# A change to a kernel

A Trainium2 kernel in raw Bass. Each change is traced through the code before it is run; then its result is given, and at the end why.

## The inputs

From the reference program:

~~~python
kernel_name = 'mk_xattn_ffn_d1_seqx_r4_7ac368'
~~~

The reference program's inputs, by name, type and shape:

~~~text
x: float32 [16, 256, 256]
ctx_1024: float32 [16, 256, 256]
mask_1x1xSxS2_ik0: int32 [1, 1, 256, 256]
L0_xattn_Wq_w: float32 [256, 256]
L0_xattn_Wq_b: float32 [256]
L0_xattn_Wk_w: float32 [256, 256]
L0_xattn_Wk_b: float32 [256]
L0_xattn_Wv_w: float32 [256, 256]
L0_xattn_Wv_b: float32 [256]
L0_xattn_Wo_w: float32 [256, 256]
L0_xattn_Wo_b: float32 [256]
L0_ffn_gate_w: float32 [8, 256]
L0_ffn_experts_gate_up: float32 [8, 704, 256]
L0_ffn_experts_down: float32 [8, 256, 352]
L0_ffn_shared_gate_w: float32 [704, 256]
L0_ffn_shared_up_w: float32 [704, 256]
L0_ffn_shared_down_w: float32 [256, 704]
L0_ffn_shared_expert_gate_w: float32 [1, 256]
~~~

## The kernel

This version passes the check below. Parts that the changes do not touch are left out, as marked.

~~~python
import concourse.bass as bass
from concourse import mybir
from contextlib import ExitStack
FP32 = mybir.dt.float32
# ... lines 5 to 10 stand in the diff
P = 128
D = 256
NB = 16
SEQ = 256
TOK = NB * SEQ
NT = TOK // P
TT = SEQ // P
DC = D // P
H = 16
DK = D // H
NP = H // 2
HG = 4
NE = 8
INTER = 352
NX = NE + 2
IC = [128, 128, 96]
FW = 2 * DC * INTER + len(IC) * D
UP0 = DC * INTER
DOWN0 = 2 * DC * INTER
ROWS = 48
EPS = 1e-5
MASKED = 2.0 ** 30
SCALE = DK ** -0.5
# ... lines 34 to 41 stand in the diff
        xr = sb(life, "xr", [P, NT, D], FP32)
        fwh = sb(life, "fwh", [P, NE, FW], FP16)
        fwl = sb(life, "fwl", [P, NE, FW], FP16)
        ident = sb(life, "ident", [P, P], FP32)
# ... lines 46 to 52 stand in the diff
        t = lambda n, s, d: sb(here, n, s, d)
        pt = lambda n, s: here.enter_context(nc.psum_tensor(n, s, FP32))
        WA = 3 * DC * D + HG * D
        aw32 = t("aw32", [P, 2176], FP32)
        awh = t("awh", [P, WA], FP16)
        awl = t("awl", [P, WA], FP16)
        bhl = t("bhl", [33, 4 * D], FP16)
        ones33 = t("ones33", [33, SEQ], FP16)
        any33 = t("any33", [33, SEQ], FP16)
        identb = t("identb", [P, P], BF16)
# ... lines 63 to 68 left out
        mv = [t(f"mv{i}", [P, TT, 2], FP32) for i in range(2)]
        ve = [t(f"ve{i}", [P, TT], FP32) for i in range(2)]
        rstd = [t(f"rstd{i}", [P, TT], FP32) for i in range(2)]
# ... lines 72 to 96 left out
        s_x = [sem(f"s_x{i}") for i in range(8)]
        s_c = [sem(f"s_c{i}") for i in range(2)]
        s_aw = sem("s_aw"); s_bias = sem("s_bias"); s_mi = sem("s_mi"); s_id = sem("s_id")
        s_fw = sem("s_fw"); s_fwd = sem("s_fwd"); s_wo = sem("s_wo")
        s_awh = sem("s_awh"); s_awl = sem("s_awl")
        s_const = sem("s_const")
        s_bh = sem("s_bh"); s_bl = sem("s_bl")
        s_idb = sem("s_idb")
        s_nz = sem("s_nz"); s_mbf = sem("s_mbf"); s_mbq = sem("s_mbq"); s_mbT = sem("s_mbT"); s_mbk = sem("s_mbk")
        s_anyb = sem("s_anyb"); s_any33 = sem("s_any33")
        s_stat = sem("s_stat"); s_pow = sem("s_pow"); s_xn = sem("s_xn")
        s_xt = sem("s_xt"); s_ct = sem("s_ct")
        s_xh = sem("s_xh"); s_xl = sem("s_xl"); s_ch = sem("s_ch"); s_cl = sem("s_cl")
        s_q = sem("s_q"); s_k = sem("s_k"); s_v = sem("s_v")
        s_qh = sem("s_qh"); s_ql = sem("s_ql"); s_kh = sem("s_kh"); s_kl = sem("s_kl"); s_vx = sem("s_vx")
        s_qw = sem("s_qw"); s_kw = sem("s_kw")
        s_qk = [sem(f"s_qk{i}") for i in range(3)]
        s_s = sem("s_s"); s_mx = sem("s_mx"); s_mt = sem("s_mt"); s_nm = sem("s_nm"); s_mw = sem("s_mw")
        s_mr = [sem(f"s_mr{i}") for i in range(3)]
        s_st = sem("s_st"); s_e = sem("s_e"); s_pv = sem("s_pv")
        s_n = sem("s_n"); s_onh = sem("s_onh"); s_onl = sem("s_onl")
        s_o = sem("s_o"); s_res = sem("s_res")
        s_free = [sem(f"s_free{i}") for i in range(2)]
        s_dch = sem("s_dch"); s_pch = sem("s_pch"); s_ach = sem("s_ach")
# ... lines 121 to 143 left out
        def _(eng):
            eng.dma_start(ident[:, :], ident_in).then_inc(s_id, 16)
            eng.dma_start(mi[:, :, :], mask.rearrange("(t p) k -> p t k", p=P)).then_inc(s_mi, 16)
            eng.dma_start(aw32[:, 0:3 * DC * D], w_in).then_inc(s_aw, 16)
# ... lines 148 to 153 left out
            eng.dma_start(xr[:, 0:4, :], xv[:, 0:4, :]).then_inc(s_x[0], 16)
            load_c(0)
            eng.dma_start(b32[0:1, :], bias_in).then_inc(s_bias, 16)
            eng.dma_start(b32[32:33, :], bias_in).then_inc(s_bias, 16)
            load_c(1)
            for n in range(1, 8):
                eng.dma_start(xr[:, 4 * n:4 * n + 4, :], xv[:, 4 * n:4 * n + 4, :]).then_inc(s_x[n], 16)
            eng.wait_ge(s_awh, 1)
            eng.wait_ge(s_awl, 1)
            eng.dma_start(aw32[:, 0:HG * D], w_o).then_inc(s_wo, 16)
            for i in range(ITER):
                if 0 < i <= NE:
                    eng.wait_ge(s_awl, 1 + i)
                    eng.dma_start(aw32[:, :], ffn_in[i - 1, :, :]).then_inc(s_fw, 16)
                b = i - 2
                if 0 <= b < NB:
                    eng.wait_ge(s_nm, b + 1)
                    eng.dma_start(m_scratch[b, :, :], nm[:, :]).then_inc(s_mw, 16)
# ... lines 172 to 176 left out
                if i < NB:
# ... lines 178 to 185 left out
                    for what, dst, s_w, parts in ((0, qs[i % 3], s_qw, (0, 0, 1)), (1, ks[i % 3], s_kw, (0, 1, 0))):
                        eng.wait_ge(s_w, 16 * (i + 1))
                        for hh in range(2):
                            for n, part in enumerate(parts):
                                row = 64 * hh + 16 * n
                                src = qk_scratch[i, what, part, hh, :, :].rearrange("(p d) t -> d p t", d=DK)
                                eng.dma_start(dst[row:row + DK, :, :], src).then_inc(s_qk[i % 3], 16)
        @block.gpsimd
        def _(eng):
            chain = [0]
            def link(ins):
                chain[0] += 1
                ins.then_inc(s_pch, 1)
                eng.wait_ge(s_pch, chain[0])
# ... lines 200 to 312 left out
        def _(eng):
            chain = [0]
            def link(ins):
                chain[0] += 1
                ins.then_inc(s_dch, 1)
                eng.wait_ge(s_dch, chain[0])
# ... lines 319 to 354 left out
            for i in range(ITER):
                for u in range(8):
# ... lines 357 to 392 left out
                    if pv and pv[1] % 4 == 3:
                        b, part = pv[0], pv[1] // 4
# ... lines 395 to 404 left out
        def _(eng):
            mm = eng.matmul
            def scores(b, n):
# ... lines 408 to 413 left out
                for pp in range(2):
                    for hh in range(2):
                        rows = slice(64 * hh, 64 * hh + ROWS)
                        at = (2 * hh + pp) * SEQ
# ... lines 418 to 420 left out
            def scores_t(b, n):
# ... lines 422 to 427 left out
                for pp in range(2):
                    for hh in range(2):
                        rows = slice(64 * hh, 64 * hh + ROWS + 1)
                        at = (2 * hh + pp) * SEQ
# ... lines 432 to 445 left out
            def transposes(kind, b, src):
                wait_bank(eng, (kind, b))
                o = bank((kind, b))
                for dc in range(DC):
                    for tt in range(TT):
                        at = dc * SEQ + tt * P
                        last = eng.transpose(o[:, at:at + P], src[:, tt, dc * P:(dc + 1) * P], ident[:, :])
                return last
            def project(kind, b, w0, srcT, ones, bias):
                wait_bank(eng, (kind, b))
                o = bank((kind, b))
                for hh in range(2):
                    oo = o[:, hh * SEQ:(hh + 1) * SEQ]
                    mm(oo, bhl[:, bias * D + hh * P:bias * D + (hh + 1) * P], ones, start=True, stop=False)
                    for dc in range(DC):
                        at = w0 + dc * D + hh * P
# ... lines 462 to 468 left out
            for kt in range(TT):
                for qt in range(TT):
                    at = kt * SEQ + qt * P
# ... lines 472 to 479 left out
            for i in range(ITER):
                for u in range(8):
# ... lines 482 to 486 left out
                    if 0 <= b < NB:
# ... lines 488 to 522 left out
                        elif kind == "v":
                            wait_bank(eng, (kind, b))
                            for tt in range(TT):
                                o = bank((kind, b))[:, tt * D:(tt + 1) * D]
                                mm(o, ones33[:, 0:P], bhl[:, 2 * D:3 * D], start=True, stop=False)
                                for dc in range(DC):
                                    for wl, xl in TERMS:
                                        w = (awh, awl)[wl]
                                        at = dc * SEQ + tt * P
                                        last = mm(o, cT[xl][:, at:at + P], w[:, WV + dc * D:WV + (dc + 1) * D],
                                                  start=False, stop=dc == DC - 1 and xl == 1)
                            last.then_inc(s_v, 1)
                    if st:
# ... lines 536 to 594 stand in the diff
                    eng.wait_ge(f_hn, k - 1)
                eng.tensor_scalar(ve[:, :], mv[k % 2][:, :, 1], EPS, None, ALU.add).then_inc(f_pch, 1)
# ... lines 597 to 635 stand in the diff
            def link(ins):
                chain[0] += 1
                ins.then_inc(f_dch, 1)
                eng.wait_ge(f_dch, chain[0])
            eng.wait_ge(f_gh, 1)
            eng.tensor_tensor(gl[:, :, :], g32[:, :, :], gh[:, :, :], ALU.subtract).then_inc(f_gl, 1)
            def stats(k):
                for j in range(BT):
                    last = eng.bn_stats(st6[:, j, :], xr[:, BT * k + j, :])
                link(last)
                for j in range(BT):
                    last = eng.bn_aggr(mv[k % 2][:, j, :], st6[:, j, :])
# ... lines 648 to 672 stand in the diff
            eng.tensor_tensor(ex[:, :, 0:NE], lg[:, :, 0:NE], b8(m8[:, :]), ALU.subtract).then_inc(f_sub, 1)
            eng.wait_ge(f_ex, 2)
            link(eng.tensor_reduce(den[:, :], ex[:, :, 0:NE], axis=AX.X, op=ALU.add))
# ... lines 676 to 699 stand in the diff
                    if j % 2 == 0:
                        eng.wait_ge(f_dn, 2 * n + j // 2 + 1)
                    if j == 0 and n:
# ... lines 703 to 712 stand in the diff
                    eng.wait_ge(f_ud, k + 1)
# ... lines 714 to 784 stand in the diff
           L0_xattn_Wv_w, L0_xattn_Wv_b, L0_xattn_Wo_w, L0_xattn_Wo_b, L0_ffn_gate_w, L0_ffn_experts_gate_up,
           L0_ffn_experts_down, L0_ffn_shared_gate_w, L0_ffn_shared_up_w, L0_ffn_shared_down_w,
           L0_ffn_shared_expert_gate_w):
    import numpy as np
    import concourse.bacc as bacc
    from concourse.bass_utils import run_bass_kernel_spmd
    a = np.asarray
    halves = np.concatenate([np.arange(h * DK, (h + 1) * DK) for hh in range(2) for h in range(hh, H, 2)])
    def rows(w):
        return a(w).reshape(DC, P, -1).transpose(1, 0, 2).reshape(P, -1)
    w_in = np.concatenate([rows(a(L0_xattn_Wq_w)[:, halves]), rows(a(L0_xattn_Wk_w)[:, halves]), rows(L0_xattn_Wv_w)], 1)
    bias = np.concatenate([a(L0_xattn_Wq_b)[halves], a(L0_xattn_Wk_b)[halves], a(L0_xattn_Wv_b), a(L0_xattn_Wo_b)])[None]
    w_o = np.zeros((HG, 4, 32, D), np.float32)
    w_o[:, :, 0:DK] = a(L0_xattn_Wo_w).reshape(HG, 4, DK, D)
    w_o = w_o.reshape(HG, P, D).transpose(1, 0, 2).reshape(P, HG * D)
    gate = np.concatenate([a(L0_ffn_experts_gate_up)[:, :INTER], a(L0_ffn_shared_gate_w).reshape(2, INTER, D)])
    up = np.concatenate([a(L0_ffn_experts_gate_up)[:, INTER:], a(L0_ffn_shared_up_w).reshape(2, INTER, D)])
    down = np.concatenate([a(L0_ffn_experts_down), a(L0_ffn_shared_down_w).reshape(D, 2, INTER).transpose(1, 0, 2)])
    ffn_w = np.zeros((NX, P, FW), np.float32)
    for e in range(NX):
        ffn_w[e, :, 0:UP0] = rows(gate[e].T)
        ffn_w[e, :, UP0:DOWN0] = rows(up[e].T)
        padded = np.zeros((len(IC) * P, D), np.float32)
# ... lines 808 to 817 stand in the diff
    d = {k: nc.dram_tensor(k, v.shape, mybir.dt.from_np(v.dtype), kind="ExternalInput").ap() for k, v in arrays.items()}
# ... lines 819 to 825 stand in the diff
~~~

## The check

Each version is built for the chip and then run in the instruction-level simulator with its race detector on. The run must end, and the outputs must be finite and agree with the reference within bounds. A version can fail by a data race, a semaphore race, a deadlock, NaN or inf, wrong values, a read of memory that it has not written, or a refusal by the build. The simulator fills memory that was never written with NaN and refuses most reads of bytes that still belong to an earlier tile. The race detector takes semaphore waits and drains, with what follows from them, as order. Queue order serves between TensorE's matmuls and transposes, except in the row-tile case below; on another engine it does not order a compute instruction's write after an earlier compute instruction's read, whatever the distance. It also counts as data races, when nothing orders them, two engines on one PSUM bank and 32-partition quadrant, reads included; two matmuls from different row tiles of one tiling mode into one bank and quadrant; and two Pool instructions in which different Q7 cores both read or both write the same 16 partitions, the cores being counted from each operand's start partition. A wait on an engine's compute instruction covers its earlier compute instructions. Most reads of SBUF or PSUM bytes last written under another tensor's name are refused, padding included.

## Change 1, to the kernel above

~~~diff
--- before.py
+++ after.py
@@ -5,6 +5,7 @@
 FP16 = mybir.dt.float16
 BF16 = mybir.dt.bfloat16
 INT32 = mybir.dt.int32
+UINT32 = mybir.dt.uint32
 ALU = mybir.AluOpType
 ACT = mybir.ActivationFunctionType
 AX = mybir.AxisListType
@@ -34,8 +35,11 @@
 BLK = 512
 NBLK = TOK // BLK
 BT = BLK // P
+TOPK = 2
+NTILE = TOPK * TOK // P + NE - 1
 TERMS = ((0, 0), (1, 0), (0, 1))
-def block_kernel(nc, x, ctx, mask, w_in, bias_in, w_o, ffn_in, gate_in, ident_in, out, qk_scratch, m_scratch):
+def block_kernel(nc, x, ctx, mask, w_in, bias_in, w_o, ffn_in, gate_in, ident_in, consts_in, out, qk_scratch, m_scratch,
+                 sorted_rows, sorted_out):
     with ExitStack() as life:
         sb = lambda stack, n, s, t: stack.enter_context(nc.sbuf_tensor(n, s, t))
         sem = lambda n: life.enter_context(nc.semaphore(n))
@@ -46,7 +50,7 @@
         neghalf = sb(life, "neghalf", [P, BT], FP32)
         attention(nc, sb, sem, life, xr, fwh, fwl, ident, neghalf,
                   x, ctx, mask, w_in, bias_in, w_o, ffn_in, ident_in, qk_scratch, m_scratch)
-        ffn(nc, sb, sem, life, xr, fwh, fwl, ident, neghalf, ffn_in, gate_in, out)
+        ffn(nc, sb, sem, life, xr, fwh, fwl, ident, neghalf, ffn_in, gate_in, consts_in, sorted_rows, sorted_out, out)
 def attention(nc, sb, sem, life, xr, fwh, fwl, ident, neghalf,
               x, ctx, mask, w_in, bias_in, w_o, ffn_in, ident_in, qk_scratch, m_scratch):
     with ExitStack() as here:
@@ -536,59 +540,116 @@
                         scores_t(*st)
                     if pv and pv[1] % 2 == 1:
                         values(pv[0], pv[1] // 2)
-def ffn(nc, sb, sem, life, xr, fwh, fwl, ident, neghalf, ffn_in, gate_in, out):
+def ffn(nc, sb, sem, life, xr, fwh, fwl, ident, neghalf, ffn_in, gate_in, consts_in, sorted_rows, sorted_out, out):
     NG = NE + 1
     with ExitStack() as here:
         t = lambda n, s, d: sb(here, n, s, d)
         pt = lambda n, s: here.enter_context(nc.psum_tensor(n, s, FP32))
-        w32 = t("w32", [P, 2, FW], FP32)
+        NGB = 4
+        staged = t("staged", [P, FW], FP32)
+        w32 = staged
+        ya = [staged[:, 2 * D * i:2 * D * (i + 1)].rearrange("p (j d) -> p j d", j=2) for i in range(NGB)]
         swh = t("swh", [P, 2, FW], FP16)
         swl = t("swl", [P, 2, FW], FP16)
         g32 = t("g32", [P, DC, NG], FP32)
         gh = t("gh", [P, DC, NG], FP16)
         gl = t("gl", [P, DC, NG], FP16)
+        consts = t("consts", [P, 2 * P + NT + NTILE], FP32)
+        identh = t("identh", [P, P], FP16)
+        below = consts[:, 0:P]
+        ones = consts[:, P:2 * P]
+        tile_starts = consts[:, 2 * P:2 * P + NT]
+        tile_ids = consts[:, 2 * P + NT:]
         st6 = t("f_st6", [P, BT, 6], FP32)
         mv = [t(f"f_mv{i}", [P, BT, 2], FP32) for i in range(2)]
         ve = t("f_ve", [P, BT], FP32)
         rstd = [t(f"f_rstd{i}", [P, BT], FP32) for i in range(2)]
         hn = t("hn", [P, BT, D], FP32)
-        hT = [t("hTh", [P, NBLK, DC, BLK], FP16), t("hTl", [P, NBLK, DC, BLK], FP16)]
+        hrow = t("hrow", [P, NT, 2 * D], FP16)
+        hT = [t("hTh", [P, 2, DC, BLK], FP16), t("hTl", [P, 2, DC, BLK], FP16)]
         lg = t("lg", [P, NT, NG], FP32)
         ex = t("ex", [P, NT, NG], FP32)
         m8 = t("m8", [P, NT], FP32)
         den = t("den", [P, NT], FP32)
-        cmp_ = t("cmp_", [P, NT, NE, NE], FP32)
+        cmp_ = hn[:, :, :].rearrange("p a b -> p (a b)")
         rank = t("rank", [P, NT, NE], FP32)
-        rank2 = t("rank2", [P, NT, NE], FP32)
-        wt = t("wt", [P, NT, NX], FP32)
-        gs = [t(f"gs{i}", [P, BLK], FP32) for i in range(2)]
+        chosen = [t(f"chosen{i}", [P, NT, NE], FP32) for i in range(2)]
+        sel = t("sel", [P, NT, NE], FP32)
+        scan = [t(f"scan{i}", [P, NT, NE], FP32) for i in range(2)]
+        ends = [t(f"ends{i}", [P, NE], FP32) for i in range(2)]
+        ntl = t("ntl", [P, NE], FP32)
+        emapf = t("emapf", [1, NTILE], FP32)
+        emap = t("emap", [1, NTILE], INT32)
+        slotf = t("slotf", [P, 2, NT], FP32)
+        slot = t("slot", [P, 2, NT], UINT32)
+        wsel = t("wsel", [P, 2, NT], FP32)
+        gs = [hn[:, 2 * i:2 * i + 2, :].rearrange("p a b -> p (a b)") for i in range(2)]
         hf = [t(f"hf{i}", [P, BLK], FP32) for i in range(2)]
         hh = [t(f"hh{i}", [P, 3, BLK], FP16) for i in range(2)]
         hl = [t(f"hl{i}", [P, 3, BLK], FP16) for i in range(2)]
+        xg = [t(f"xg{i}", [P, 2 * D], FP16) for i in range(3)]
+        xgT = [t(f"xgT{i}", [P, 2, DC, P], FP16) for i in range(2)]
+        ys = [t(f"ys{i}", [P, D], FP32) for i in range(3)]
         ps_g = [pt(f"ps_g{i}", [P, BLK]) for i in range(2)]
         ps_u = [pt(f"ps_u{i}", [P, BLK]) for i in range(2)]
         ps_d = [pt(f"ps_d{i}", [P, 2 * D]) for i in range(4)]
-        f_sw = sem("f_sw"); f_swh = sem("f_swh"); f_swl = sem("f_swl"); f_g = sem("f_g"); f_gh = sem("f_gh"); f_gl = sem("f_gl")
+        half_of = lambda ps: ps[:, :].bitcast(FP16)
+        f_sw = sem("f_sw"); f_swh = sem("f_swh"); f_swl = sem("f_swl"); f_g = sem("f_g"); f_gh = sem("f_gh")
+        f_gl = sem("f_gl"); f_c = sem("f_c"); f_idh = sem("f_idh")
         f_stat = sem("f_stat"); f_pow = sem("f_pow"); f_hn = sem("f_hn"); f_t = sem("f_t")
+        f_rh = sem("f_rh"); f_rl = sem("f_rl")
         f_h = sem("f_h"); f_l = sem("f_l"); f_lg = sem("f_lg"); f_lgc = sem("f_lgc")
-        f_sub = sem("f_sub"); f_ex = sem("f_ex"); f_w = sem("f_w")
+        f_sub = sem("f_sub"); f_ex = sem("f_ex"); f_sel = sem("f_sel"); f_cnt = sem("f_cnt"); f_slot = sem("f_slot")
+        f_emap = sem("f_emap"); f_w = sem("f_w")
         f_gd = sem("f_gd"); f_ud = sem("f_ud"); f_si = sem("f_si"); f_hf = sem("f_hf"); f_hh = sem("f_hh")
         f_hl = sem("f_hl"); f_dn = sem("f_dn"); f_acc = sem("f_acc"); f_out = sem("f_out")
         f_dch = sem("f_dch"); f_pch = sem("f_pch")
-        steps = [(blk, e) for blk in range(NBLK) for e in range(NX)]
+        f_zero = sem("f_zero"); f_zs = sem("f_zs"); f_sc = sem("f_sc")
+        r_x = [sem(f"r_x{i}") for i in range(3)]
+        r_t = sem("r_t"); r_tx = sem("r_tx"); r_g = sem("r_g"); r_u = sem("r_u"); r_si = sem("r_si"); r_hf = sem("r_hf")
+        r_ht = sem("r_ht"); r_hh = sem("r_hh"); r_hl = sem("r_hl"); r_y = sem("r_y"); r_ys = sem("r_ys")
+        r_pad = sem("r_pad"); f_bt = sem("f_bt"); f_bh = sem("f_bh"); f_bl = sem("f_bl")
+        r_st = [sem(f"r_st{i}") for i in range(3)]
+        r_ga = [sem(f"r_ga{i}") for i in range(NGB)]
+        r_add = sem("r_add")
+        HB = NBLK // 2
+        steps = [(blk, e) for blk in range(NBLK) for e in range(2)]
+        half_steps = len(steps) // 2
         NC = len(IC)
         block = here.enter_context(nc.Block())
         @block.sync
         def _(eng):
-            eng.dma_start(w32[:, :, :], ffn_in[NE:NX, :, :].rearrange("e p w -> p e w")).then_inc(f_sw, 16)
             eng.dma_start(g32[:, :, :], gate_in.rearrange("(c p) e -> p c e", p=P)).then_inc(f_g, 16)
+            eng.dma_start(consts[:, :], consts_in).then_inc(f_c, 16)
+            for e in range(2):
+                if e:
+                    eng.wait_ge(f_swl, e)
+                eng.dma_start(w32[:, :], ffn_in[NE + e, :, :]).then_inc(f_sw, 16)
+            eng.wait_ge(f_zero, 1)
+            eng.dma_start(sorted_rows.rearrange("(n p) w -> p n w", p=P),
+                          xg[0][:, :].unsqueeze(1).broadcast_to([P, NTILE, 2 * D])).then_inc(f_zs, 16)
+            def load(k):
+                if k == 0:
+                    eng.wait_ge(f_sc, 16 * 2 * NT)
+                if k >= 3:
+                    eng.wait_ge(r_t, k - 2)
+                eng.dma_start(xg[k % 3][:, :], sorted_rows[k * P:(k + 1) * P, :]).then_inc(r_x[k % 3], 16)
+            load(0)
+            load(1)
+            for k in range(NTILE):
+                if k + 2 < NTILE:
+                    load(k + 2)
+                eng.wait_ge(r_ys, k + 1)
+                eng.dma_start(sorted_out[k * P:(k + 1) * P, :], ys[k % 3][:, :]).then_inc(r_st[k % 3], 16)
             ov = out.rearrange("(n p) d -> p n d", p=P)
             for blk in range(NBLK):
-                eng.wait_ge(f_acc, NX * 2 * (blk + 1))
+                eng.wait_ge(r_add, BT * (blk + 1))
+                eng.wait_ge(f_acc, 4 * (blk + 1))
                 eng.dma_start(ov[:, BT * blk:BT * (blk + 1), :], xr[:, BT * blk:BT * (blk + 1), :]).then_inc(f_out, 16)
             eng.wait_ge(f_out, 16 * NBLK)
         @block.gpsimd
         def _(eng):
+            eng.memset(xg[0][:, :], 0.0).then_inc(f_zero, 1)
             for k in range(NBLK):
                 eng.wait_ge(f_stat, k + 1)
                 if k >= 2:
@@ -597,39 +658,91 @@
                 eng.wait_ge(f_pch, k + 1)
                 eng.tensor_tensor(rstd[k % 2][:, :], ve[:, :], neghalf[:, :], ALU.pow).then_inc(f_pow, 1)
                 eng.wait_ge(f_pow, k + 1)
-            eng.wait_ge(f_sw, 16)
-            eng.tensor_copy(swh[:, :, :], w32[:, :, :]).then_inc(f_swh, 1)
-            eng.wait_ge(f_swh, 1)
-            eng.tensor_tensor(swl[:, :, :], w32[:, :, :], swh[:, :, :], ALU.subtract).then_inc(f_swl, 1)
-            for n, (blk, e) in enumerate(steps):
-                for c, m in enumerate(IC):
-                    k = NC * n + c
-                    eng.wait_ge(f_hf, k + 1)
-                    if n >= 2:
-                        eng.wait_ge(f_dn, 2 * (n - 1))
-                    eng.tensor_copy(hh[n % 2][0:m, c, :], hf[k % 2][0:m, :]).then_inc(f_hh, 1)
-                    eng.wait_ge(f_hh, k + 1)
-                    eng.tensor_tensor(hl[n % 2][0:m, c, :], hf[k % 2][0:m, :], hh[n % 2][0:m, c, :],
-                                      ALU.subtract).then_inc(f_hl, 1)
+                if k < 2:
+                    eng.wait_ge(f_swh, k + 1)
+                    eng.tensor_tensor(swl[:, k, :], w32[:, :], swh[:, k, :], ALU.subtract).then_inc(f_swl, 1)
+            eng.wait_ge(f_zs, 16)
+            eng.wait_ge(f_slot, 2)
+            eng.wait_ge(f_rl, NBLK)
+            eng.wait_ge(f_rh, NBLK)
+            for n in range(NT):
+                for j in range(2):
+                    eng.indirect_dma_start(sorted_rows, bass.IndirectOffsetOnAxis(slot[:, j, n:n + 1], 0),
+                                           hrow[:, n, :], None).then_inc(f_sc, 16)
+            for i in range(3):
+                eng.wait_ge(r_st[i], 16 * len(range(i, NTILE, 3)))
+            for n in range(NT):
+                if n >= NGB:
+                    eng.wait_ge(r_add, n - NGB + 1)
+                for j in range(2):
+                    eng.indirect_dma_start(ya[n % NGB][:, j, :], None, sorted_out,
+                                           bass.IndirectOffsetOnAxis(slot[:, j, n:n + 1], 0)).then_inc(r_ga[n % NGB], 16)
         @block.scalar
         def _(eng):
             eng.wait_ge(f_g, 16)
             eng.activation(gh[:, :, :], g32[:, :, :], ACT.Copy).then_inc(f_gh, 1)
+            eng.activation(identh[:, :], ident[:, :], ACT.Copy).then_inc(f_idh, 1)
             for k in range(NBLK):
+                if k < 2:
+                    eng.wait_ge(f_sw, 16 * (k + 1))
+                    eng.activation(swh[:, k, :], w32[:, :], ACT.Copy).then_inc(f_swh, 1)
+                eng.wait_ge(f_hn, k + 1)
+                eng.activation(hrow[:, BT * k:BT * (k + 1), 0:D], hn[:, :, :], ACT.Copy).then_inc(f_rh, 1)
                 eng.wait_ge(f_t, k + 1)
-                for dc in range(DC):
-                    last = eng.activation(hT[0][:, k, dc, :], (ps_g[0], ps_u[0])[dc][:, :], ACT.Copy)
-                    last.then_inc(f_h, 1)
+                if k >= 2:
+                    eng.wait_ge(f_lg, k - 1)
+                eng.activation(hT[0][:, k % 2, :, :], half_of(ps_g[k % 2]).rearrange("p (c t) -> p c t", c=DC),
+                               ACT.Copy).then_inc(f_h, 1)
             eng.wait_ge(f_sub, 1)
             eng.activation(ex[:, :, 0:NE], ex[:, :, 0:NE], ACT.Exp).then_inc(f_ex, 1)
             eng.activation(ex[:, :, NE:NG], lg[:, :, NE:NG], ACT.Exp, scale=-1.0).then_inc(f_ex, 1)
-            for n, (blk, e) in enumerate(steps):
+            def shared(n):
                 for c, m in enumerate(IC):
                     k = NC * n + c
                     eng.wait_ge(f_gd, k + 1)
                     if k >= 2:
                         eng.wait_ge(f_hf, k - 1)
                     eng.activation(gs[k % 2][0:m, :], ps_g[k % 2][0:m, :], ACT.Silu).then_inc(f_si, 1)
+                    eng.wait_ge(f_hf, k + 1)
+                    if n >= 2:
+                        eng.wait_ge(f_dn, 2 * (n - 1))
+                    eng.activation(hh[n % 2][0:m, c, :], hf[k % 2][0:m, :], ACT.Copy).then_inc(f_hh, 1)
+            def block_T(blk):
+                eng.wait_ge(f_bt, blk + 1)
+                eng.activation(hT[0][:, blk % 2, :, :], half_of(ps_d[2]).rearrange("p (c t) -> p c t", c=DC),
+                               ACT.Copy).then_inc(f_bh, 1)
+            block_T(0)
+            for n in range(half_steps):
+                shared(n)
+                if n % 2 and n + 1 < half_steps:
+                    block_T((n + 1) // 2)
+            for k in range(NTILE + 2):
+                if k < NTILE:
+                    eng.wait_ge(r_g, k + 1)
+                    if k >= 2:
+                        eng.wait_ge(r_hf, k - 1)
+                    else:
+                        eng.wait_ge(f_hf, NC * half_steps)
+                    eng.activation(gs[k % 2][:, 0:INTER], ps_g[k % 2][:, 0:INTER], ACT.Silu).then_inc(r_si, 1)
+                if 0 <= k - 1 < NTILE:
+                    eng.wait_ge(r_ht, k)
+                    if k - 1 >= 2:
+                        eng.wait_ge(r_y, k - 2)
+                    else:
+                        eng.wait_ge(f_dn, 2 * half_steps)
+                    eng.activation(hh[(k - 1) % 2][:, :, 0:P],
+                                   ps_d[1 + (k - 1) % 2][:, 0:3 * P].rearrange("p (c t) -> p c t", c=3),
+                                   ACT.Copy).then_inc(r_hh, 1)
+                if 0 <= k - 2 < NTILE:
+                    eng.wait_ge(r_y, k - 1)
+                    if k - 2 >= 3:
+                        eng.wait_ge(r_st[(k - 2) % 3], 16 * ((k - 2) // 3))
+                    eng.activation(ys[(k - 2) % 3][:, :], ps_d[3][:, 0:D], ACT.Copy).then_inc(r_ys, 1)
+            block_T(HB)
+            for n in range(half_steps, len(steps)):
+                shared(n)
+                if n % 2 and n + 1 < len(steps):
+                    block_T((n + 1) // 2)
         @block.vector
         def _(eng):
             chain = [0]
@@ -648,25 +761,33 @@
                 last.then_inc(f_stat, 1)
                 eng.wait_ge(f_stat, k + 1)
             stats(0)
-            for k in range(NBLK):
+            for k in range(NBLK + 1):
                 if k + 1 < NBLK:
                     stats(k + 1)
-                eng.wait_ge(f_pow, k + 1)
+                if k < NBLK:
+                    eng.wait_ge(f_pow, k + 1)
+                    if k:
+                        eng.wait_ge(f_rh, k)
+                        eng.wait_ge(f_rl, k)
+                    for j in range(BT):
+                        last = eng.tensor_scalar(hn[:, j, :], xr[:, BT * k + j, :], mv[k % 2][:, j, 0:1],
+                                                 rstd[k % 2][:, j:j + 1], ALU.subtract, ALU.mult)
+                    last.then_inc(f_hn, 1)
+                    eng.wait_ge(f_hn, k + 1)
+                    eng.wait_ge(f_rh, k + 1)
+                    eng.tensor_tensor(hrow[:, BT * k:BT * (k + 1), D:2 * D], hn[:, :, :],
+                                      hrow[:, BT * k:BT * (k + 1), 0:D], ALU.subtract).then_inc(f_rl, 1)
                 if k:
-                    eng.wait_ge(f_t, k)
-                for j in range(BT):
-                    last = eng.tensor_scalar(hn[:, j, :], xr[:, BT * k + j, :], mv[k % 2][:, j, 0:1],
-                                             rstd[k % 2][:, j:j + 1], ALU.subtract, ALU.mult)
-                last.then_inc(f_hn, 1)
-                eng.wait_ge(f_hn, k + 1)
-                eng.wait_ge(f_h, 2 * k + 2)
-                for dc in range(DC):
-                    last = eng.tensor_tensor(hT[1][:, k, dc, :], (ps_g[0], ps_u[0])[dc][:, :], hT[0][:, k, dc, :],
-                                             ALU.subtract)
-                last.then_inc(f_l, 1)
-                eng.wait_ge(f_lg, k + 1)
-                eng.tensor_copy(lg[:, BT * k:BT * k + BT, :],
-                                ps_d[0][:, 0:16 * BT].rearrange("p (j c) -> p j c", c=16)[:, :, 0:NG]).then_inc(f_lgc, 1)
+                    b = k - 1
+                    eng.wait_ge(f_t, b + 1)
+                    if b >= 2:
+                        eng.wait_ge(f_lg, b - 1)
+                    eng.tensor_copy(hT[1][:, b % 2, :, :],
+                                    half_of(ps_u[b % 2]).rearrange("p (c t) -> p c t", c=DC)).then_inc(f_l, 1)
+                    eng.wait_ge(f_lg, b + 1)
+                    eng.tensor_copy(lg[:, BT * b:BT * b + BT, :],
+                                    ps_d[b % 2][:, 0:16 * BT].rearrange("p (j c) -> p j c", c=16)[:, :, 0:NG])\
+                        .then_inc(f_lgc, 1)
             eng.wait_ge(f_lgc, NBLK)
             link(eng.tensor_reduce(m8[:, :], lg[:, :, 0:NE], axis=AX.X, op=ALU.max))
             b8 = lambda a: a.unsqueeze(2).broadcast_to([P, NT, NE])
@@ -676,24 +797,64 @@
             link(eng.reciprocal(den[:, :], den[:, :]))
             sc = lg[:, :, 0:NE]
             link(eng.tensor_tensor(sc, ex[:, :, 0:NE], b8(den[:, :]), ALU.mult))
-            by_e = sc.unsqueeze(3).broadcast_to([P, NT, NE, NE])
-            by_j = sc.unsqueeze(2).broadcast_to([P, NT, NE, NE])
-            link(eng.tensor_tensor(cmp_[:, :, :, :], by_j, by_e, ALU.is_gt))
-            link(eng.tensor_reduce(rank[:, :, :], cmp_[:, :, :, :], axis=AX.X, op=ALU.add))
-            link(eng.tensor_tensor(cmp_[:, :, :, :], by_j, by_e, ALU.is_equal))
-            link(eng.memset(rank2[:, :, 0:1], 0.0))
-            for e in range(1, NE):
-                last = eng.tensor_reduce(rank2[:, :, e:e + 1], cmp_[:, :, e, 0:e], axis=AX.X, op=ALU.add)
-            link(last)
-            link(eng.tensor_tensor(rank[:, :, :], rank[:, :, :], rank2[:, :, :], ALU.add))
-            link(eng.tensor_scalar(rank[:, :, :], rank[:, :, :], 2.0, None, ALU.is_lt))
-            link(eng.tensor_tensor(wt[:, :, 0:NE], rank[:, :, :], sc, ALU.mult))
+            for part in range(2):
+                rows = slice(part * NT // 2, (part + 1) * NT // 2)
+                c4 = cmp_.rearrange("p (n e j) -> p n e j", e=NE, j=NE)
+                by_e = sc[:, rows, :].unsqueeze(3).broadcast_to([P, NT // 2, NE, NE])
+                by_j = sc[:, rows, :].unsqueeze(2).broadcast_to([P, NT // 2, NE, NE])
+                link(eng.tensor_tensor(c4, by_j, by_e, ALU.is_gt))
+                link(eng.tensor_reduce(rank[:, rows, :], c4, axis=AX.X, op=ALU.add))
+                link(eng.tensor_tensor(c4, by_j, by_e, ALU.is_equal))
+                if part == 0:
+                    link(eng.memset(sel[:, :, 0:1], 0.0))
+                for e in range(1, NE):
+                    last = eng.tensor_reduce(sel[:, rows, e:e + 1], c4[:, :, e, 0:e], axis=AX.X, op=ALU.add)
+                link(last)
+            link(eng.tensor_tensor(rank[:, :, :], rank[:, :, :], sel[:, :, :], ALU.add))
+            eng.tensor_scalar(sel[:, :, :], rank[:, :, :], 2.0, None, ALU.is_lt).then_inc(f_sel, 1)
+            for j in range(2):
+                link(eng.tensor_scalar(chosen[j][:, :, :], rank[:, :, :], float(j), None, ALU.is_equal))
+            for j in range(2):
+                link(eng.tensor_tensor(ex[:, :, 0:NE], chosen[j][:, :, :], sc, ALU.mult))
+                link(eng.tensor_reduce(wsel[:, j, :], ex[:, :, 0:NE], axis=AX.X, op=ALU.add))
             link(eng.tensor_scalar(ex[:, :, NE:NG], ex[:, :, NE:NG], 1.0, None, ALU.add))
-            link(eng.reciprocal(ex[:, :, NE:NG], ex[:, :, NE:NG]))
+            eng.reciprocal(ex[:, :, NE:NG], ex[:, :, NE:NG]).then_inc(f_w, 1)
+            eng.wait_ge(f_w, 1)
+            eng.wait_ge(f_cnt, 1)
+            before = ps_d[2][:, 0:NT * NE].rearrange("p (n e) -> p n e", e=NE)
+            total = ps_d[2][:, NT * NE:2 * NT * NE].rearrange("p (n e) -> p n e", e=NE)
+            link(eng.tensor_copy(scan[0][:, :, :], total))
+            cur, step = 0, 1
+            while step < NT:
+                eng.tensor_copy(scan[1 - cur][:, 0:step, :], scan[cur][:, 0:step, :])
+                link(eng.tensor_tensor(scan[1 - cur][:, step:NT, :], scan[cur][:, step:NT, :],
+                                       scan[cur][:, 0:NT - step, :], ALU.add))
+                cur, step = 1 - cur, 2 * step
+            c3 = cmp_[:, 0:NE * NT].rearrange("p (e n) -> p e n", e=NE)
+            link(eng.tensor_tensor(c3, scan[cur][:, NT - 1, :].unsqueeze(2).broadcast_to([P, NE, NT]),
+                                   tile_starts.unsqueeze(1).broadcast_to([P, NE, NT]), ALU.is_gt))
+            link(eng.tensor_reduce(ntl[:, :], c3, axis=AX.X, op=ALU.add))
+            link(eng.tensor_copy(ends[0][:, :], ntl[:, :]))
+            at, step = 0, 1
+            while step < NE:
+                eng.tensor_copy(ends[1 - at][:, 0:step], ends[at][:, 0:step])
+                link(eng.tensor_tensor(ends[1 - at][:, step:NE], ends[at][:, step:NE], ends[at][:, 0:NE - step], ALU.add))
+                at, step = 1 - at, 2 * step
+            ce = cmp_[0:1, 0:NTILE * (NE - 1)].rearrange("p (n e) -> p n e", e=NE - 1)
+            link(eng.tensor_tensor(ce, ends[at][0:1, 0:NE - 1].unsqueeze(1).broadcast_to([1, NTILE, NE - 1]),
+                                   tile_ids[0:1, :].unsqueeze(2).broadcast_to([1, NTILE, NE - 1]), ALU.is_le))
+            link(eng.tensor_reduce(emapf[:, :], ce, axis=AX.X, op=ALU.add))
+            eng.tensor_copy(emap[:, :], emapf[:, :]).then_inc(f_emap, 1)
+            link(eng.tensor_tensor(ntl[:, :], ends[at][:, :], ntl[:, :], ALU.subtract))
+            link(eng.tensor_scalar(ntl[:, :], ntl[:, :], float(P), None, ALU.mult))
+            link(eng.tensor_tensor(scan[cur][:, :, :], total, scan[cur][:, :, :], ALU.subtract))
+            link(eng.tensor_tensor(scan[cur][:, :, :], before, scan[cur][:, :, :], ALU.subtract))
+            link(eng.tensor_tensor(scan[cur][:, :, :], scan[cur][:, :, :],
+                                   ntl[:, :].unsqueeze(1).broadcast_to([P, NT, NE]), ALU.add))
             for j in range(2):
-                last = eng.tensor_copy(wt[:, :, NE + j:NE + j + 1], ex[:, :, NE:NG])
-            link(last)
-            nacc = [0]
+                link(eng.tensor_tensor(ex[:, :, 0:NE], chosen[j][:, :, :], scan[cur][:, :, :], ALU.mult))
+                link(eng.tensor_reduce(slotf[:, j, :], ex[:, :, 0:NE], axis=AX.X, op=ALU.add))
+                eng.tensor_copy(slot[:, j, :], slotf[:, j, :]).then_inc(f_slot, 1)
             def combine(n):
                 blk, e = steps[n]
                 for j in range(BT):
@@ -703,10 +864,10 @@
                         eng.wait_ge(f_acc, 2 * n)
                     tile = xr[:, BT * blk + j, :]
                     src = ps_d[2 * (n % 2) + j // 2][:, (j % 2) * D:(j % 2 + 1) * D]
-                    last = eng.scalar_tensor_tensor(tile, src, wt[:, BT * blk + j, e:e + 1], tile, ALU.mult, ALU.add)
+                    last = eng.scalar_tensor_tensor(tile, src, ex[:, BT * blk + j, NE:NG], tile, ALU.mult, ALU.add)
                     if j % 2:
                         last.then_inc(f_acc, 1)
-            for n in range(len(steps)):
+            def shared(n):
                 for c, m in enumerate(IC):
                     k = NC * n + c
                     eng.wait_ge(f_si, k + 1)
@@ -714,71 +875,231 @@
                     if k >= 2:
                         eng.wait_ge(f_hl, k - 1)
                     eng.tensor_tensor(hf[k % 2][0:m, :], ps_u[k % 2][0:m, :], gs[k % 2][0:m, :], ALU.mult).then_inc(f_hf, 1)
-                    if c == 0 and n >= 2:
-                        combine(n - 2)
-            combine(len(steps) - 2)
+                    eng.wait_ge(f_hh, k + 1)
+                    eng.tensor_tensor(hl[n % 2][0:m, c, :], hf[k % 2][0:m, :], hh[n % 2][0:m, c, :],
+                                      ALU.subtract).then_inc(f_hl, 1)
+            def gathered(n):
+                eng.wait_ge(r_ga[n % NGB], 32 * (n // NGB + 1))
+                tile = xr[:, n, :]
+                if n >= BT * HB and n % BT == 0:
+                    eng.wait_ge(f_acc, 4 * (n // BT + 1))
+                link(eng.scalar_tensor_tensor(tile, ya[n % NGB][:, 0, :], wsel[:, 0, n:n + 1], tile, ALU.mult, ALU.add))
+                eng.scalar_tensor_tensor(tile, ya[n % NGB][:, 1, :], wsel[:, 1, n:n + 1], tile, ALU.mult, ALU.add)\
+                    .then_inc(r_add, 1)
+            def block_T(blk):
+                eng.wait_ge(f_bt, blk + 1)
+                eng.tensor_copy(hT[1][:, blk % 2, :, :],
+                                half_of(ps_d[3]).rearrange("p (c t) -> p c t", c=DC)).then_inc(f_bl, 1)
+            block_T(0)
+            for n in range(half_steps):
+                shared(n)
+                if n % 2 and n + 1 < half_steps:
+                    block_T((n + 1) // 2)
+                if n:
+                    combine(n - 1)
+            combine(half_steps - 1)
+            for i in range(2):
+                eng.memset(hf[i][:, INTER:3 * P], 0.0).then_inc(r_pad, 1)
+            eng.wait_ge(r_pad, 2)
+            def transposed(k):
+                eng.wait_ge(r_t, k + 1)
+                if k >= 2:
+                    eng.wait_ge(r_u, k - 1)
+                eng.tensor_copy(xgT[k % 2][:, :, :, :],
+                                half_of(ps_d[0])[:, 0:4 * P].rearrange("p (l c t) -> p l c t", l=2, c=DC)).then_inc(r_tx, 1)
+            transposed(0)
+            for k in range(NTILE + 1):
+                if k < NTILE:
+                    eng.wait_ge(r_si, k + 1)
+                    eng.wait_ge(r_u, k + 1)
+                    if k >= 2:
+                        eng.wait_ge(r_ht, k - 1)
+                    eng.tensor_tensor(hf[k % 2][:, 0:INTER], ps_u[k % 2][:, 0:INTER], gs[k % 2][:, 0:INTER],
+                                      ALU.mult).then_inc(r_hf, 1)
+                if k:
+                    b = k - 1
+                    eng.wait_ge(r_hh, b + 1)
+                    eng.tensor_tensor(hl[b % 2][:, :, 0:P], ps_d[1 + b % 2][:, 0:3 * P].rearrange("p (c t) -> p c t", c=3),
+                                      hh[b % 2][:, :, 0:P], ALU.subtract).then_inc(r_hl, 1)
+                if k + 1 < NTILE:
+                    transposed(k + 1)
+            done = 0
+            block_T(HB)
+            for n in range(half_steps, len(steps)):
+                shared(n)
+                if n % 2 and n + 1 < len(steps):
+                    block_T((n + 1) // 2)
+                if n > half_steps:
+                    combine(n - 1)
+                ready = BT * HB if n == half_steps else BT * (steps[n - 1][0] + steps[n - 1][1])
+                for _ in range(4):
+                    if done < ready:
+                        gathered(done)
+                        done += 1
             combine(len(steps) - 1)
+            while done < NT:
+                gathered(done)
+                done += 1
         @block.tensor
         def _(eng):
             mm = eng.matmul
-            for k in range(NBLK):
-                eng.wait_ge(f_hn, k + 1)
+            eng.wait_ge(f_idh, 1)
+            for k in range(NBLK + 1):
+                if k < NBLK:
+                    eng.wait_ge(f_rh, k + 1)
+                    eng.wait_ge(f_rl, k + 1)
+                    if k >= 2:
+                        eng.wait_ge(f_h, k - 1)
+                        eng.wait_ge(f_l, k - 1)
+                    for ps, part in ((ps_g[k % 2], 0), (ps_u[k % 2], 1)):
+                        for dc in range(DC):
+                            for j in range(BT):
+                                at = part * D + dc * P
+                                last = eng.transpose(half_of(ps)[:, dc * BLK + j * P:dc * BLK + (j + 1) * P],
+                                                     hrow[:, BT * k + j, at:at + P], identh[:, :])
+                    last.then_inc(f_t, 1)
                 if k:
-                    eng.wait_ge(f_l, k)
-                for dc in range(DC):
+                    b = k - 1
+                    eng.wait_ge(f_h, b + 1)
+                    eng.wait_ge(f_l, b + 1)
+                    if b == 0:
+                        eng.wait_ge(f_gl, 1)
+                    if b >= 2:
+                        eng.wait_ge(f_lgc, b - 1)
                     for j in range(BT):
-                        last = eng.transpose((ps_g[0], ps_u[0])[dc][:, j * P:(j + 1) * P], hn[:, j, dc * P:(dc + 1) * P],
-                                             ident[:, :])
-                last.then_inc(f_t, 1)
-                eng.wait_ge(f_l, k + 1)
-                if k == 0:
-                    eng.wait_ge(f_gl, 1)
-                else:
-                    eng.wait_ge(f_lgc, k)
-                for j in range(BT):
-                    for dc in range(DC):
-                        for wl, xl in TERMS:
-                            last = mm(ps_d[0][:, 16 * j:16 * j + NG], hT[xl][:, k, dc, j * P:(j + 1) * P],
-                                      (gh, gl)[wl][:, dc, :], start=dc == 0 and (wl, xl) == (0, 0),
-                                      stop=dc == DC - 1 and xl == 1)
-                last.then_inc(f_lg, 1)
-            eng.wait_ge(f_lgc, NBLK)
-            def weights(e):
-                return ((fwh, fwl), e) if e < NE else ((swh, swl), e - NE)
+                        for dc in range(DC):
+                            for wl, xl in TERMS:
+                                last = mm(ps_d[b % 2][:, 16 * j:16 * j + NG], hT[xl][:, b % 2, dc, j * P:(j + 1) * P],
+                                          (gh, gl)[wl][:, dc, :], start=dc == 0 and (wl, xl) == (0, 0),
+                                          stop=dc == DC - 1 and xl == 1)
+                    last.then_inc(f_lg, 1)
             def up(n):
                 blk, e = steps[n]
-                if n == NE:
-                    eng.wait_ge(f_swl, 1)
-                parts, e = weights(e)
+                eng.wait_ge(f_bh, blk + 1)
+                eng.wait_ge(f_bl, blk + 1)
                 for c, m in enumerate(IC):
                     k = NC * n + c
                     for w0, o, s_out in ((0, ps_g[k % 2], f_gd), (UP0, ps_u[k % 2], f_ud)):
-                        if k >= 2:
+                        if n == half_steps and c < 2:
+                            eng.wait_ge(r_hf, NTILE)
+                        elif k >= 2:
                             eng.wait_ge(f_si if w0 == 0 else f_hf, k - 1)
                         for dc in range(DC):
                             at = w0 + dc * INTER + P * c
                             for wl, xl in TERMS:
-                                last = mm(o[0:m, :], parts[wl][:, e, at:at + m], hT[xl][:, blk, dc, :],
+                                last = mm(o[0:m, :], (swh, swl)[wl][:, e, at:at + m], hT[xl][:, blk % 2, dc, :],
                                           start=dc == 0 and (wl, xl) == (0, 0), stop=dc == DC - 1 and xl == 1)
                         last.then_inc(s_out, 1)
             def down(n):
                 blk, e = steps[n]
-                parts, e = weights(e)
                 eng.wait_ge(f_hl, NC * n + NC)
                 if n >= 2:
                     eng.wait_ge(f_acc, 2 * (n - 1))
+                if n == half_steps:
+                    eng.wait_ge(r_ys, NTILE)
+                    eng.wait_ge(r_hl, NTILE)
                 for j in range(BT):
                     o = ps_d[2 * (n % 2) + j // 2][:, (j % 2) * D:(j % 2 + 1) * D]
                     for c, m in enumerate(IC):
                         at = DOWN0 + c * D
                         for wl, xl in TERMS:
-                            last = mm(o, (hh, hl)[xl][n % 2][0:m, c, j * P:(j + 1) * P], parts[wl][0:m, e, at:at + D],
+                            last = mm(o, (hh, hl)[xl][n % 2][0:m, c, j * P:(j + 1) * P], (swh, swl)[wl][0:m, e, at:at + D],
                                       start=c == 0 and (wl, xl) == (0, 0), stop=c == NC - 1 and xl == 1)
                     if j % 2:
                         last.then_inc(f_dn, 1)
-            for n in range(len(steps)):
+            eng.wait_ge(f_swl, 2)
+            eng.wait_ge(f_lgc, NBLK)
+            eng.wait_ge(f_c, 16)
+            eng.wait_ge(f_sel, 1)
+            for lhs, at in ((below, 0), (ones, NT * NE)):
+                last = mm(ps_d[2][:, at:at + NT * NE], lhs, sel[:, :, :], start=True, stop=True)
+            last.then_inc(f_cnt, 1)
+            eng.wait_ge(f_slot, 2)
+            def block_T(blk):
+                n = 2 * blk
+                if n == half_steps:
+                    eng.wait_ge(r_ys, NTILE)
+                    eng.wait_ge(r_hl, NTILE)
+                elif n:
+                    eng.wait_ge(f_acc, 2 * (n - 2))
+                else:
+                    eng.wait_ge(f_lgc, NBLK)
+                for part in range(2):
+                    for dc in range(DC):
+                        for j in range(BT):
+                            at = part * D + dc * P
+                            last = eng.transpose(half_of(ps_d[2 + part])[:, dc * BLK + j * P:dc * BLK + (j + 1) * P],
+                                                 hrow[:, BT * blk + j, at:at + P], identh[:, :])
+                last.then_inc(f_bt, 1)
+            block_T(0)
+            for n in range(half_steps):
                 up(n)
+                if n % 2 and n + 1 < half_steps:
+                    block_T((n + 1) // 2)
                 if n:
+                    down(n - 1)
+            down(half_steps - 1)
+            expert = [None]
+            def rows_T(k):
+                eng.wait_ge(r_x[k % 3], 16 * (k // 3 + 1))
+                if k:
+                    eng.wait_ge(r_tx, k)
+                else:
+                    eng.wait_ge(f_acc, 2 * half_steps)
+                for part in range(2):
+                    for dc in range(DC):
+                        at = part * DC + dc
+                        last = eng.transpose(half_of(ps_d[0])[:, at * P:(at + 1) * P],
+                                             xg[k % 3][:, at * P:(at + 1) * P], identh[:, :])
+                last.then_inc(r_t, 1)
+            eng.wait_ge(f_emap, 1)
+            experts = {}
+            rows_T(0)
+            for k in range(NTILE + 2):
+                if k < NTILE:
+                    experts[k] = e = eng.value_load(emap[0:1, k:k + 1], min_val=0, max_val=NE - 1)
+                    eng.wait_ge(r_tx, k + 1)
+                    for w0, o, s_out in ((0, ps_g[k % 2], r_g), (UP0, ps_u[k % 2], r_u)):
+                        if k >= 2:
+                            eng.wait_ge(r_si if w0 == 0 else r_hf, k - 1)
+                        else:
+                            eng.wait_ge(f_hf, NC * half_steps)
+                        for dc in range(DC):
+                            for wl, xl in TERMS:
+                                last = mm(o[:, 0:INTER], xgT[k % 2][:, xl, dc, :],
+                                          (fwh, fwl)[wl][:, bass.ds(e, 1), w0 + dc * INTER:w0 + (dc + 1) * INTER],
+                                          start=dc == 0 and (wl, xl) == (0, 0), stop=dc == DC - 1 and xl == 1)
+                        last.then_inc(s_out, 1)
+                if 0 <= k - 1 < NTILE:
+                    b = k - 1
+                    eng.wait_ge(r_hf, b + 1)
+                    if b >= 2:
+                        eng.wait_ge(r_hl, b - 1)
+                    for c in range(3):
+                        last = eng.transpose(ps_d[1 + b % 2][:, c * P:(c + 1) * P], hf[b % 2][:, c * P:(c + 1) * P],
+                                             ident[:, :])
+                    last.then_inc(r_ht, 1)
+                if k + 1 < NTILE:
+                    rows_T(k + 1)
+                if 0 <= k - 2 < NTILE:
+                    b = k - 2
+                    eng.wait_ge(r_hl, b + 1)
+                    if b:
+                        eng.wait_ge(r_ys, b)
+                    e = experts.pop(b)
+                    for c in range(3):
+                        at = DOWN0 + c * D
+                        for wl, xl in TERMS:
+                            last = mm(ps_d[3][:, 0:D], (hh, hl)[xl][b % 2][:, c, 0:P],
+                                      (fwh, fwl)[wl][:, bass.ds(e, 1), at:at + D],
+                                      start=c == 0 and (wl, xl) == (0, 0), stop=c == 2 and xl == 1)
+                    last.then_inc(r_y, 1)
+            block_T(HB)
+            for n in range(half_steps, len(steps)):
+                up(n)
+                if n % 2 and n + 1 < len(steps):
+                    block_T((n + 1) // 2)
+                if n > half_steps:
                     down(n - 1)
             down(len(steps) - 1)
 def kernel(x, ctx_1024, mask_1x1xSxS2_ik0, L0_xattn_Wq_w, L0_xattn_Wq_b, L0_xattn_Wk_w, L0_xattn_Wk_b,
@@ -808,10 +1129,13 @@
         padded[0:INTER] = down[e].T
         ffn_w[e, :, DOWN0:] = padded.reshape(len(IC), P, D).transpose(1, 0, 2).reshape(P, -1)
     router = np.concatenate([a(L0_ffn_gate_w), a(L0_ffn_shared_expert_gate_w)]).T
+    consts = np.concatenate([np.triu(np.ones((P, P)), 1), np.ones((P, P)),
+                             np.broadcast_to(np.arange(NT) * P, (P, NT)), np.broadcast_to(np.arange(NTILE), (P, NTILE))],
+                            1).astype(np.float32)
     arrays = {
         "x_dram": a(x).reshape(TOK, D), "ctx_dram": a(ctx_1024).reshape(TOK, D),
         "mask_dram": a(mask_1x1xSxS2_ik0).reshape(SEQ, SEQ), "w_in_dram": w_in, "bias_dram": bias, "w_o_dram": w_o,
-        "ffn_dram": ffn_w, "router_dram": router, "ident_dram": np.eye(P, dtype=np.float32),
+        "ffn_dram": ffn_w, "router_dram": router, "ident_dram": np.eye(P, dtype=np.float32), "consts_dram": consts,
     }
     arrays = {k: np.ascontiguousarray(v) for k, v in arrays.items()}
     nc = bacc.Bacc("TRN2", target_bir_lowering=False, num_devices=1)
@@ -819,7 +1143,10 @@
     out = nc.dram_tensor("out_dram", (TOK, D), FP32, kind="ExternalOutput").ap()
     qk_scratch = nc.dram_tensor("qk_scratch", (NB, 2, 2, 2, P, SEQ), FP16, kind="Internal").ap()
     m_scratch = nc.dram_tensor("m_scratch", (NB, H, SEQ), FP16, kind="Internal").ap()
+    sorted_rows = nc.dram_tensor("sorted_rows", (NTILE * P, 2 * D), FP16, kind="Internal").ap()
+    sorted_out = nc.dram_tensor("sorted_out", (NTILE * P, D), FP32, kind="Internal").ap()
     block_kernel(nc, d["x_dram"], d["ctx_dram"], d["mask_dram"], d["w_in_dram"], d["bias_dram"], d["w_o_dram"],
-                 d["ffn_dram"], d["router_dram"], d["ident_dram"], out, qk_scratch, m_scratch)
+                 d["ffn_dram"], d["router_dram"], d["ident_dram"], d["consts_dram"], out, qk_scratch, m_scratch,
+                 sorted_rows, sorted_out)
     r = run_bass_kernel_spmd(nc, [arrays], core_ids=[0])
     return r.results[0]["out_dram"].reshape(NB, SEQ, D)
~~~

### Trace

1. Hunks in diff order.
   - Header: adds `UINT32`, `TOPK`, `NTILE = 2*4096//128 + 7 = 71`, and DRAM arguments `consts_in`, `sorted_rows`, `sorted_out`.
   - ffn tensors: `w32` halves into `staged`, shared with `ya`. `cmp_` and `gs` become views of `hn`. New are `consts`, `identh`, `hrow`, `chosen`, `sel`, `scan`, `ends`, `ntl`, `emapf`, `emap`, `slotf`, `slot`, `wsel`, `xg`, `xgT`, `ys`. `hT` shrinks to two slots. About 30 semaphores are added.
   - Sync: zero fill, `load(k)`, stores of `ys`, output waits on `r_add` and `f_acc`.
   - Pool: zero memset, `swl` in two parts, 64 scatters, 64 gathers.
   - ScalarE: `hrow`, `hT`, the shared expert in halves, the routed loop of 73 trips.
   - VectorE: `hrow` low half, ranking, prefix sums, slots, routed loop, `gathered`.
   - TensorE: fp16 transposes, counts, shared halves, routed loop with `rows_T`.
   - Host: `consts` and two DRAM scratch tensors.

2. Space. Kept tensors: 32768 + 2*34816 + 512 + 16 = 102928 bytes per partition. For ffn:
   - `staged`, `swh`, `swl`: 26112; gates 144; `consts` 1436; `identh` 256; statistics 208; `hn` 4096; `hrow` 32768.
   - `hT` 8192; `lg`, `ex` 2304; `m8`, `den` 256; `rank`, `chosen`, `sel`, `scan` 6144; `ends`, `ntl` 96; `emapf`, `emap` 568.
   - Slots and `wsel` 768; `hf` 4096; `hh`, `hl` 12288; `xg`, `xgT`, `ys` 8192.

   That is 107924, total 210852. The Trainium skill's SBUF page leaves about 208 KiB, so about 2,000 remain. Small-tensor rounding stays far below that. PSUM is eight one-bank tensors. It fits.

3. Router pipeline. Does the two-slot `hT` or a PSUM bank get overwritten early?
   - PE trip k=2 writes `ps_g[0]`, `ps_u[0]` after `f_h >= 1` and `f_l >= 1`, the readers of block 0.
   - ScalarE k=2 writes `hT[0]` slot 0 after `f_lg >= 1`. VectorE at b=2 does likewise.
   - `ps_d[b % 2]` is gated by `eng.wait_ge(f_lgc, b - 1)`.
   - Trip k=8 runs only the logits of block 7.
   - `hn` is rewritten only after `f_rh` and `f_rl` reach k.

   The fp16 transposes start at multiples of 128 halves, so each pair fills an aligned word. Nothing overlaps.

4. Can Pool's `f_swh` wait tie a knot here? At k=1 Pool emits `f_pow` before waiting for `f_swh` 2. That needs `f_sw` 32, which needs `f_swl` 1 from Pool's k=0. The chain advances.

5. Ranking and slots. `cmp_` holds 1024 floats, exactly 16*8*8 per part, and each rewrite follows a `link`. Its first write follows the last `hn` reads, because `f_t` 8 implies `f_rl` 8. `scan` takes steps 1, 2, 4, 8, 16 and ends in `scan[1]`. The strictly upper `below` as stationary operand gives counts over earlier partitions. `total - scan`, then `before` minus that, then `+ ntl` gives the slot. `ps_d[2]` holds two 256-column results, each a single-matmul group, so clearing bits loses nothing. The values hold.

6. Scatter. `f_zs` is waited before the scatters, and `load(0)` waits `f_sc` for 16*64 = 1024, the full count. That also orders the reuse of `xg[0]` after the zero fill's read. Destination rows are distinct.

7. Shared experts, first half.
   - `block_T(1)` at n=1 waits `f_acc` 0, but readers of `ps_d[2]`, `ps_d[3]` were covered by `f_bh` 1 and `f_bl` 1 in `up(0)`.
   - `block_T(2)` waits `f_acc` 4, meaning `combine(1)`. `down(1)` was issued at n=2, so VectorE can reach it.
   - `block_T(3)` waits 8, likewise satisfied.
   - `hh` reuse waits `f_dn`, and VectorE inherits that through `f_hh`.

   This half ends with `f_acc` 16.

8. Routed loop: do the loads run far enough ahead of the transposes? Sync has:
   `load(0)`, `load(1)`, then per k: `load(k + 2)`, `eng.wait_ge(r_ys, k + 1)`, the store.
   - Sync k=0 issues `load(2)`, then holds at `r_ys >= 1`.
   - `load(3)` stands in sync trip k=1, so it is issued only after `r_ys >= 1`.

   TensorE, in its order:
   - before the loop: `rows_T(0)`, using load 0;
   - k=0: up matmuls of tile 0, `rows_T(1)`;
   - k=1: up of tile 1, transposes of `hf` for tile 0, `rows_T(2)`, using load 2;
   - k=2: up of tile 2, transposes for tile 1, then `rows_T(3)`, and only afterwards the down matmuls of b=0 that emit `r_y`.

9. Following that to its waits. `rows_T(3)` begins with `eng.wait_ge(r_x[k % 3], 16 * (k // 3 + 1))`, which is `r_x[0] >= 32`. Only `load(0)` has raised it, to 16. The second 16 comes from `load(3)`, behind `r_ys >= 1`. That increment is ScalarE's copy of `ps_d[3]` into `ys[0]` at its k=2, after `eng.wait_ge(r_y, k - 1)`, `r_y >= 1`. `r_y` rises on the down matmuls of b=0, which sit behind `rows_T(3)` in the TensorE stream.

   Is there another producer? `load` is called only by sync, and `r_ys` and `r_y` each have one incrementing line. A wait in the TensorE stream holds the matmuls programmed after it; the pull-ahead the Trainium skill's tensor-engine page allows concerns LDWEIGHTS only. So `load(3)` → `r_ys` → `r_y` → `rows_T(3)` → `load(3)` is a closed cycle on every schedule.

10. Do the earlier trips get there? `rows_T(1)` waits `r_tx` 1, from VectorE's `transposed(0)`. `rows_T(2)` waits `r_tx` 2, from `transposed(1)` at VectorE's k=0. In k=2, `up` needs `r_tx` 3, from `transposed(2)` after `r_hl` 1, which needs `r_hh` 1, which needs `r_ht` 1 from TensorE k=1. All arrive, so the stall is reached.

11. Remaining places, briefly. `gathered(n)` waits `32 * (n // 4 + 1)`, with reuse gated by `r_add`. For tiles from 16 up, `f_acc` covers the shared sum. `ya` overwrites `staged` only after all `r_st`, far behind the `swl` reads. Pool's final waits of 24, 24 and 23 stores match 71 tiles. No race appears there, though the run should not reach them. The builder's handling of `value_load` with `bass.ds` and of a 3-D moving operand is not shown.

12. Weighing. Build refusal over register-indexed operands is possible but nothing printed points to it. No race or bad value was found before the routed loop. The cycle at `rows_T(3)` does not depend on timing: sync, TensorE and ScalarE should stop with `r_x[0]` at 16, `r_ys` at 0 and `r_y` at 0, and the forecast is a deadlock.

Verdict before the run: it deadlocks (chance of passing: 4 in 100).

### Result

The version deadlocked.

~~~text
DeadlockException: Deadlock detected!
simulate(): machine quiescent with 6 timeline(s) still parked — deadlock:
  Core 0: PE waits for SP, SP waits for ACT, ACT waits for PE.
  Core 0: PE is stuck at I-11121 (EventSemaphore, just before kernel.py:1052): r_x0 (Sem212) is 16 and must be >= 32. SP I-6571 (DMACopy, kernel.py:636) would add 16, but comes 1 instruction after I-6569, where SP is stuck; 22 more instructions would add to it.
  Core 0: SP is stuck at I-6569 (DMACopy, kernel.py:643): r_ys (Sem225) is 0 and must be >= 1. ACT I-7553 (Activation, kernel.py:740) would add 1, but ACT is stuck at it; 70 more instructions would add to it.
  Core 0: ACT is stuck at I-7553 (Activation, kernel.py:740): r_y (Sem224) is 0 and must be >= 1. PE I-11159 (Matmult, kernel.py:1093) would add 1, but comes 19 instructions after I-11121, where PE is stuck; 70 more instructions would add to it.
  Core 0: DVE is stuck at I-8873 (EventSemaphore, just before kernel.py:908): r_t (Sem215) is 3 and must be >= 4. PE I-11125 (Matmult, kernel.py:1052) would add 1, but comes 4 instructions after I-11121, where PE is stuck; 67 more instructions would add to it.
  Core 0: PL is stuck at I-7122 (EventSemaphore, just before kernel.py:678): r_st0 (Sem230) is 0 and must be >= 384. SP I-6569 (DMACopy, kernel.py:643) would add 16, but SP is stuck at it; 23 more instructions would add to it.
~~~

## Trying a fix

Step 9 found this: `r_x0` is 16 and must be 32, SP waits for `r_ys` 1, ACT for `r_y` 1. A repair must issue `load(3)` before the first `r_ys` wait; its buffer needs only `r_t` 1, so reading three tiles ahead suffices.

~~~diff
--- before.py
+++ after.py
@@ -637,7 +637,8 @@
             load(0)
             load(1)
+            load(2)
             for k in range(NTILE):
-                if k + 2 < NTILE:
-                    load(k + 2)
+                if k + 3 < NTILE:
+                    load(k + 3)
                 eng.wait_ge(r_ys, k + 1)
                 eng.dma_start(sorted_out[k * P:(k + 1) * P, :], ys[k % 3][:, :]).then_inc(r_st[k % 3], 16)
~~~

`load(k + 3)` waits for `r_t` at `k + 1`, the transposes that free its buffer, and stands before the `r_ys` wait. `rows_T(k + 1)` then needs only `r_ys` at `k - 2`, whose down matmuls precede it. All 71 loads remain, and three buffers and semaphores still suffice. Space is unchanged. Risk remains in the later routed trips, gathers, second shared half and final values, which the stall kept from running; the recount finds no fault there. Chance of passing: 85 in 100.

The patched version passed the check.

The run confirms that issuing `load(3)` before the first `r_ys` wait opens the ring and that nothing behind it fails the check; the patched version was not run on a chip. The patch cures the fault and gives up no overlap or part of the change. "needs only `r_ys`" is false: `rows_T(k + 1)` also waits for `r_tx` at `k + 1`. "A repair must issue `load(3)` before the first `r_ys` wait" is too strict: placing the down matmuls before `rows_T(k + 1)` in the TensorE stream would open the ring too (not run).

## Why change 1 failed

The rule that decides the case: a wait holds every later instruction of its engine's stream, so waits that close a ring across streams stall on every schedule. The message itself shows it: each missing increment stands on its engine's stuck instruction or behind it.

Before change 1 the sync stream of `ffn` had no load behind a result's wait: its two loads came first, and only output stores followed.

A chip would hang too (not run); the Trainium skill's hang page names an unsatisfiable set of semaphore waits as a cause of hangs.

The trace in hindsight. The forecast was right, and by the right cause. Steps 8, 9 and 10 decided it, and they hold; step 12's values match the message.

Step 1 is loose to the point of error in "About 30 semaphores are added": 30 names are new, but three of them (`r_x`, `r_st`, `r_ga`) are lists of 3, 3 and 4, so 37 semaphores are added.

Step 2's total, 210852 bytes with about 2,000 left, recounts; its rounding allowance was a guess, and the build bears out the fit. Step 11's doubt about `value_load` with `bass.ds` is settled in the simulator: the failing version builds, and the patched version, which leaves those lines unchanged, passes.

To carry over. When a software-pipelined loop is split over engines, compare each queue's prefetch distance: a load queued behind a store's wait must not feed work that the consuming engine issues ahead of the result that store awaits.
